# A change to a kernel

A Trainium2 kernel in Tile. Each change is traced through the code before it is run; then its result is given, and at the end why.

## The inputs

From the reference program:

~~~python
kernel_name = 'mk_gnn_resnorm_d1_gnn_r8_91c47e'
~~~

The reference program's inputs, by name, type and shape:

~~~text
x: float32 [6250, 128]
src: int32 [106250]
dst: int32 [106250]
edge_attr_64: float32 [106250, 64]
edge_weight: float32 [106250]
node_vec: float32 [6250]
L0_gnn_time_w: float32 [32]
L0_gnn_time_b: float32 [32]
L0_gnn_Wq1: float32 [128, 128]
L0_gnn_bq1: float32 [128]
L0_gnn_Wk1: float32 [128, 128]
L0_gnn_bk1: float32 [128]
L0_gnn_Wv1: float32 [128, 128]
L0_gnn_bv1: float32 [128]
L0_gnn_We1: float32 [96, 128]
L0_gnn_Ws1: float32 [128, 128]
L0_gnn_bs1: float32 [128]
L0_gnn_Wq2: float32 [128, 128]
L0_gnn_bq2: float32 [128]
L0_gnn_Wk2: float32 [128, 128]
L0_gnn_bk2: float32 [128]
L0_gnn_Wv2: float32 [128, 128]
L0_gnn_bv2: float32 [128]
L0_gnn_We2: float32 [96, 128]
L0_gnn_Ws2: float32 [128, 128]
L0_gnn_bs2: float32 [128]
L0_gnn_bn_g: float32 [128]
L0_gnn_bn_b: float32 [128]
~~~

## The kernel

This version passes the check below. Parts that the changes do not touch are left out, as marked.

~~~python
from contextlib import ExitStack
import concourse.bass as bass
import concourse.tile as tile
from concourse import mybir
from concourse._compat import with_exitstack
F32 = mybir.dt.float32
I32 = mybir.dt.int32
AF = mybir.ActivationFunctionType
OP = mybir.AluOpType
AX = mybir.AxisListType
P = 128
D = 128
H = 2
C = D // H
MSG = 64
TD = 32
ED = TD + MSG
GT = 4
GE = GT * P
LOG_GE = 9
RW = MSG + 3
# ... lines 22 to 34 left out
T = 8
CE = T * P
NN = P // H
NQ = 4
GN = NN // NQ
GH = P // NQ
QE = CE // NQ
NC = 104
NG = NQ * NC
EW = ED + 1
BITS = 8
PAD = 1 << 13
EC = ED + 2 * BITS
FW = 1 + D + EC
# ... lines 49 to 54 left out
def general(ctx: ExitStack, tc: tile.TileContext, x, src, dst, edge_attr_64, edge_weight, node_vec,
            time_w, time_b, conv1, conv2, bn_g, bn_b, out):
    nc = tc.nc
    N = x.shape[0]
    E = src.shape[0]
    NB = -(-N // P)
    NP = NB * P
    NF = N // P
    NR = N - NF * P
    EP = next(p for p in range(P, 0, -1) if E % p == 0)
    EC = E // EP
    G = E // GE + NB
    const = ctx.enter_context(tc.tile_pool(name="const", bufs=1))
    dram = ctx.enter_context(tc.tile_pool(name="dram", bufs=1, space=bass.MemoryType.DRAM))
# ... lines 69 to 78 left out
    ident = const.tile([P, P], F32, name="ident")
    nc.vector.tensor_scalar(ident, jp, 0.0, None, op0=OP.is_equal)
    before = const.tile([P, P], F32, name="before")
    nc.vector.tensor_scalar(before, jp, 0.0, None, op0=OP.is_gt)
# ... lines 83 to 90 left out
        nc.sync.dma_start(t, bass.AP(tensor=ap.tensor, offset=ap.offset, ap=[[0, P], [1, n]]))
# ... lines 92 to 102 left out
    ew = op.tile([EP, EC], F32, name="ew")
# ... lines 104 to 115 left out
    for c, w in ((1, conv1), (2, conv2)):
        wq = const.tile([P, D], F32, name=f"wq{c}")
# ... lines 118 to 126 left out
        bq = column(f"bq{c}", w["bq"])
# ... lines 128 to 136 left out
    step = RW * GT * (-(-64 // GT))
# ... lines 138 to 152 left out
    with tc.tile_pool(name="ow", bufs=2) as ow, tc.tile_pool(name="ops", bufs=1, space=bass.MemoryType.PSUM) as ops:
# ... lines 154 to 179 left out
        rows = const.tile([P, G], I32, name="rows")
        nc.vector.tensor_scalar(rows, blk, float(P), row, op0=OP.mult, op1=OP.add)
# ... lines 182 to 200 left out
    def project(c, b0, n, hT, kv_d, qt_d, work, psum):
        wq, bqs, wkvs, bkvs, _ = wt[c]
# ... lines 203 to 218 left out
    with tc.tile_pool(name="pw", bufs=2) as pw, tc.tile_pool(name="pps", bufs=2, space=bass.MemoryType.PSUM) as pps:
        for b0 in range(0, NB, 4):
            n = min(4, NB - b0)
            pt = pps.tile([P, GE], F32, name="pt")
# ... lines 223 to 228 left out
    ea3 = edge_attr_64.rearrange("(p j) d -> p j d", j=EC)
    with tc.tile_pool(name="rw", bufs=3) as rwp:
        for j0 in range(0, EC, ecols):
            js = slice(j0, j0 + ecols)
            r = rwp.tile([EP, ecols, RW], F32, name="r")
            nc.sync.dma_start(r[:, :, :MSG], ea3[:, js, :])
            nc.scalar.copy(r[:, :, MSG], ew[:, js])
            nc.scalar.copy(r[:, :, MSG + 1], srcf[:, js])
            nc.scalar.copy(r[:, :, MSG + 2], lo1[:, js])
            for j in range(ecols):
                s = nc.gpsimd.indirect_dma_start(
                    out=rec_d, out_offset=bass.IndirectOffsetOnAxis(ap=pos[:, j0 + j:j0 + j + 1], axis=0),
                    in_=r[:, j, :], in_offset=None)
                tc.declare_no_dep(s.ins, group="records", reason="each edge has a slot of its own")
# ... lines 243 to 246 left out
    def encode(r, kv, work):
        def t3(name):
            return work.tile([P, GT, TD], F32, name=name)
        shape = [P, GT, TD]
        rel = work.tile([P, GT], F32, name="rel")
        nc.vector.tensor_sub(rel, kv[:, :, 2 * D], r[:, :, ED])
        arg = t3("arg")
        nc.vector.tensor_mul(arg, rel[:, :, None].to_broadcast(shape), tw[:, None, :].to_broadcast(shape))
        nc.vector.tensor_add(arg, arg, tb[:, None, :].to_broadcast(shape))
        k = t3("turns")
        nc.vector.tensor_scalar(k, arg, INV_2PI, ROUND, op0=OP.mult, op1=OP.add)
        nc.vector.tensor_scalar(k, k, ROUND, None, op0=OP.subtract)
        for part in (PI_A, PI_B, PI_C):
            nc.vector.scalar_tensor_tensor(arg, k, -part, arg, op0=OP.mult, op1=OP.add)
        z = t3("z")
        nc.scalar.activation(z, arg, AF.Square)
# ... lines 263 to 266 left out
        nc.scalar.activation(r[:, :, :TD], h, AF.Copy, bias=COS[0])
    def conv(c, kv_d, qt_d, agg_d):
        we = wt[c][4]
        w = 2 * D + (c == 1)
        with ExitStack() as cs:
            load = cs.enter_context(tc.tile_pool(name=f"load{c}", bufs=3))
            work = cs.enter_context(tc.tile_pool(name=f"work{c}", bufs=3))
            state = cs.enter_context(tc.tile_pool(name=f"state{c}", bufs=2))
            p_tr = cs.enter_context(tc.tile_pool(name=f"p_tr{c}", bufs=3, space=bass.MemoryType.PSUM))
            p_s = cs.enter_context(tc.tile_pool(name=f"p_s{c}", bufs=2, space=bass.MemoryType.PSUM))
            p_pt = cs.enter_context(tc.tile_pool(name=f"p_pt{c}", bufs=2, space=bass.MemoryType.PSUM))
            p_av = cs.enter_context(tc.tile_pool(name=f"p_av{c}", bufs=1, space=bass.MemoryType.PSUM))
# ... lines 279 to 284 left out
            def front(g):
                rowsg = rows[:, g:g + 1]
                eat = load.tile([ED, GE], F32, name="eat")
                if c == 1:
                    r = load.tile([P, GT, TD + RW], F32, name="r")
                    nc.sync.dma_start(r[:, :, TD:], rec_d[g * GE:(g + 1) * GE, :].rearrange("(t p) d -> p t d", p=P))
                    nc.vector.tensor_copy(srcs[:, g, :], r[:, :, ED + 1])
                    nc.vector.tensor_copy(dloc[:, g, :], r[:, :, ED + 2])
                else:
                    nc.sync.dma_start(eat, eat_d[g])
                qt = load.tile([P, P], F32, name="qt")
                nc.gpsimd.indirect_dma_start(out=qt, out_offset=None, in_=qt_d,
                                             in_offset=bass.IndirectOffsetOnAxis(ap=rowsg, axis=0))
                kv = load.tile([P, GT, w], F32, name="kv")
                for t in range(GT):
                    nc.gpsimd.indirect_dma_start(out=kv[:, t, :], out_offset=None, in_=kv_d,
                                                 in_offset=bass.IndirectOffsetOnAxis(ap=srcs[:, g, t:t + 1], axis=0))
                if c == 1:
                    encode(r, kv, work)
                    pe = p_tr.tile([P, GE], F32, name="pe", tag="tr")
                    for t in range(GT):
                        nc.tensor.transpose(pe[:ED, t * P:(t + 1) * P], r[:, t, :ED], ident)
                    nc.scalar.copy(eat, pe[:ED])
# ... lines 308 to 311 left out
                kve = work.tile([P, GT, 2, D], F32, name="kve")
# ... lines 313 to 315 left out
                for t in range(GT):
                    nc.tensor.transpose(pk[:, t * P:(t + 1) * P], kve[:, t, 0, :], ident)
                kt = work.tile([P, GE], F32, name="kt")
                nc.scalar.copy(kt, pk)
                pd = p_tr.tile([P, GE], F32, name="pd", tag="tr")
                for t in range(GT):
                    nc.tensor.transpose(pd[:, t * P:(t + 1) * P], dloc[:, g, t:t + 1].to_broadcast([P, P]), ident)
                mask = work.tile([P, GE], F32, name="mask")
                nc.vector.tensor_scalar(mask, pd, row1, MASKED, op0=OP.not_equal, op1=OP.mult)
                return qt, kve, kt, mask
            def back(g, qt, kve, kt, mask):
                nonlocal m, den, acc
                rowsg = rows[:, g:g + 1]
                s = work.tile([P, H, GE], F32, name="s")
                top = work.tile([P, H], F32, name="top")
# ... lines 331 to 335 left out
                mp = work.tile([P, H], F32, name="mp")
# ... lines 337 to 339 left out
                neg = work.tile([P, H], F32, name="neg")
                nc.vector.tensor_scalar(neg, m, -1.0, None, op0=OP.mult)
                drop = work.tile([P, H], F32, name="drop")
                nc.vector.tensor_add(drop, mp, neg)
                keep = work.tile([P, H], F32, name="keep")
                nc.scalar.activation(keep, drop, AF.Exp)
                nc.vector.tensor_scalar(keep, keep, same[:, g:g + 1], None, op0=OP.mult)
                sums = work.tile([P, H], F32, name="sums")
                pv = p_av.tile([P, H, C], F32, name="pv")
                for h in range(H):
                    nc.scalar.activation(s[:, h, :], s[:, h, :], AF.Exp, bias=neg[:, h:h + 1],
                                         accum_out=sums[:, h:h + 1])
                    pp = p_pt.tile([P, GT, P], F32, name="pp")
                    for t in range(GT):
                        nc.tensor.transpose(pp[:, t, :], s[:, h, t * P:(t + 1) * P], ident)
                    pt = work.tile([P, GT, P], F32, name="pt")
                    nc.scalar.copy(pt, pp)
                    for t in range(GT):
                        nc.tensor.matmul(pv[:, h, :], pt[:, t, :], kve[:, t, 1, h * C:(h + 1) * C],
# ... lines 359 to 367 left out
                inv = work.tile([P, H], F32, name="inv")
                nc.vector.tensor_scalar(inv, den, 1e-30, None, op0=OP.max)
                nc.vector.reciprocal(inv, inv)
                res = work.tile([P, D], F32, name="res")
                nc.vector.tensor_mul(res.rearrange("p (h c) -> p h c", h=H), acc,
                                     inv[:, :, None].to_broadcast([P, H, C]))
                nc.gpsimd.indirect_dma_start(out=agg_d, out_offset=bass.IndirectOffsetOnAxis(ap=rowsg, axis=0),
# ... lines 375 to 380 left out
    with ExitStack() as bs:
        one = bs.enter_context(tc.tile_pool(name="bn1", bufs=1))
        pw = bs.enter_context(tc.tile_pool(name="bnw", bufs=2))
        pps = bs.enter_context(tc.tile_pool(name="bnp", bufs=2, space=bass.MemoryType.PSUM))
        hT = one.tile([P, NP], F32, name="hT")
        for b0 in range(0, NB, 4):
# ... lines 387 to 390 left out
            pt = pps.tile([P, GE], F32, name="pt")
            for i in range(n):
                nc.tensor.transpose(pt[:, i * P:(i + 1) * P], a[:, i, :], ident)
            nc.scalar.copy(hT[:, b0 * P:(b0 + n) * P], pt[:, :n * P])
# ... lines 395 to 407 left out
        for b0 in range(0, NB, 4):
            n = min(4, NB - b0)
            cols = slice(b0 * P, (b0 + n) * P)
            nc.scalar.activation(hT[:, cols], hT[:, cols], AF.Relu, bias=bnb, scale=scale)
            project(2, b0, n, hT[:, cols], kv2_d, qt2_d, pw, pps)
    conv(2, kv2_d, qt2_d, agg2_d)
    with tc.tile_pool(name="ln", bufs=2) as ln:
# ... lines 415 to 441 left out
def load_features(nc, pl, x, node_vec):
    N = x.shape[0]
    NF = N // P
    NR = N - NF * P
    rows = pl.rows = pl.hT[:, :NF * (1 + D)].rearrange("p (b d) -> p b d", d=1 + D)
    pl.cuts = list(zip(range(0, NF, 12), [*range(12, NF, 12), NF]))
    nc.sync.dma_start(pl.times, node_vec[:NF * P].rearrange("(p b) -> p b", b=NF))
    for i, (b0, b1) in enumerate(pl.cuts):
        nc.sync.dma_start(rows[:, b0:b1, 1:], x[:NF * P, :].rearrange("(p b) d -> p b d", b=NF)[:, b0:b1])
        if i == 0:
            nc.sync.dma_start(pl.rest[:NR, 1:], x[NF * P:N, :])
            nc.sync.dma_start(pl.rest[:NR, 0:1], node_vec[NF * P:N].rearrange("(p a) -> p a", a=1))
def pass_features(nc, pl, dram, N):
    NF = pl.rows.shape[1]
    pl.xv_d = dram.tile([N, 1 + D], F32, name="xv_d")
    to = pl.xv_d[:NF * P, :].rearrange("(p b) d -> p b d", b=NF)
    for i, (b0, b1) in enumerate(pl.cuts):
        nc.vector.tensor_copy(pl.rows[:, b0:b1, 0], pl.times[:, b0:b1])
        nc.sync.dma_start(to[:, b0:b1], pl.rows[:, b0:b1])
        if i == 0:
            nc.sync.dma_start(pl.xv_d[NF * P:N, :], pl.rest[:N - NF * P])
        yield
def room(nc, pl, const, c, w, brief=None):
# ... lines 465 to 476 stand in the diff
    eng.dma_start(t, ap.rearrange("(p a) -> p a", a=1))
    return t
def broadcast(nc, const, name, ap, n):
    t = const.tile([P, n], F32, name=name)
    nc.sync.dma_start(t, bass.AP(tensor=ap.tensor, offset=ap.offset, ap=[[0, P], [1, n]]))
    return t
def load_others(nc, pl, const, conv2, bn_g, bn_b):
    for i, (to, ap) in enumerate(pl.later):
        nc.sync.dma_start(to, ap)
        if i % 2:
            yield
    pl.bs2 = broadcast(nc, const, "fbs2", conv2["bs"], D)
    yield
    pl.bng = load_column(nc.sync, const, "fbng", bn_g)
    pl.bnb = load_column(nc.sync, const, "fbnb", bn_b)
    yield
def matrices(nc, pl, c, const, bank, brief=None):
    wq, wk, web, bq, bk = pl.raw[c]
    turned = []
    for i, w in enumerate((wq, wk, web)):
        pt = bank()
        nc.tensor.transpose(pt, w, pl.ident)
        t = (brief or const).tile([P, P], F32, name=f"ftr{c}{i}")
        if i < 2:
# ... lines 501 to 507 stand in the diff
    wqt, wkt, wett = turned
    for i, kt in enumerate((wkt, wett)):
        for h in range(H):
            r = slice(h * C, (h + 1) * C)
            pm = bank()
            nc.tensor.matmul(pm, wqt[r, :], kt[r, :], start=True, stop=True)
            a = const.tile([P, P], F32, name=f"fm{c}{h}{i}")
            nc.scalar.activation(a, pm, AF.Copy, scale=-1.0 / C ** 0.5)
            pb = bank()
            nc.tensor.matmul(pb[:, 0:1], kt[r, :], bq[r, :], start=True, stop=True)
            b = const.tile([P, 1], F32, name=f"fb{c}{h}{i}")
            nc.vector.tensor_scalar(b, pb[:, 0:1], -1.0 / C ** 0.5, None, op0=OP.mult)
            pl.mats[c].append((a, b))
            yield
    if c == 0:
        pl.mats[c].append((pl.ws[0], pl.bs1))
def codes(nc, pl, const, mw, bank):
    cn = mw.tile([P, P], F32, name="fcn")
    nc.vector.memset(cn, 0.0)
    bits = mw.tile([P, BITS], I32, name="fnbits")
    nc.vector.tensor_tensor(bits, pl.lanes.to_broadcast([P, BITS]), pl.bitm, OP.bitwise_and)
    nc.vector.tensor_scalar(cn[:, ED:ED + BITS], bits, 0.0, APART, op0=OP.not_equal, op1=OP.mult)
    nc.vector.tensor_scalar(cn[:, ED + BITS:EC], bits, 0.0, APART, op0=OP.is_equal, op1=OP.mult)
    pt = bank()
    nc.tensor.transpose(pt, cn, pl.ident)
    pl.code = const.tile([P, P], F32, name="fcode")
    nc.vector.tensor_copy(pl.code, pt)
def tables(nc, pl, c, fT, b0, work, bank):
    o = work.tile([P, GE, H, 2], F32, name="fo", tag="fo", bufs=1)
    for i, (a, b) in enumerate(pl.mats[c]):
        pg = bank()
        pl.step = nc.tensor.matmul(pg, a, fT, start=True, stop=True)
        if i == 2 * H:
            skip = work.tile([P, GE], F32, name="fskip", tag="fskip", bufs=1)
            nc.scalar.activation(skip, pg, AF.Identity, bias=b)
            nc.scalar.dma_start(pl.skip_d[:, b0 * GE:(b0 + 1) * GE], skip)
        elif i < H:
            nc.scalar.activation(o[:, :, i, 0], pg, AF.Identity, bias=b)
# ... lines 546 to 552 left out
def turn_features(nc, pl, mp, N):
    xT = pl.xT
    NF = pl.rows.shape[1]
    nc.vector.memset(xT[:, N:], 0.0)
    lanes = xT[:, :NF * P].rearrange("d (p b) -> d b p", b=NF)
    for b0 in range(0, NF, 4):
        n = min(4, NF - b0)
        px = mp.tile([P, 4, P], F32, name="fpx")
        for i in range(n):
            nc.tensor.transpose(px[:, i], pl.rows[:, b0 + i, 1:], pl.ident)
        eng = nc.scalar.copy if b0 // 4 % 2 else nc.vector.tensor_copy
        eng(lanes[:, b0:b0 + n], px[:, :n])
    if N > NF * P:
        px = mp.tile([P, 4, P], F32, name="fpx")
        nc.tensor.transpose(px[:, 0], pl.rest[:, 1:], pl.ident)
        nc.vector.tensor_copy(xT[:, NF * P:N], px[:, 0, :N - NF * P])
@with_exitstack
def ordered(ctx: ExitStack, tc: tile.TileContext, pl, x, dst, edge_attr_64, conv2, bn_g, bn_b, out):
    nc = tc.nc
    N = x.shape[0]
    E = dst.shape[0]
    NP = pl.NP
    hT = pl.hT
    ident, wv, web, tw, tb = pl.ident, pl.wv, pl.web, pl.tw, pl.tb
    const = ctx.enter_context(tc.tile_pool(name="fconst", bufs=1))
    dram = ctx.enter_context(tc.tile_pool(name="fdram", bufs=1, space=bass.MemoryType.DRAM))
    h_d = dram.tile([N + NN, D], F32, name="h_d")
    hn_d = dram.tile([N, D], F32, name="hn_d")
# ... lines 581 to 587 stand in the diff
        return max(0, N - GN * (NG - j)), min(N - GN if j % NQ else N - NN, GN * j)
    def window(k, g):
        if k == NC - 1:
            return range(2 * g - 3, 2 * g + 1)
        return range(max(2 * g - 1, 0 if k == 0 else -1), 2 * g + 2 + (k == g == 0))
    whole = (E - (NC - 1) * CE) // P
    qpi = const.tile([P, 1], F32, name="qpi")
    nc.vector.memset(qpi, HALF_PI)
    eps = const.tile([NN, 1], F32, name="feps")
    nc.vector.memset(eps, EPS)
    place_of = pl.place_of
    target = const.tile([P, NC], F32, name="ftarget")
    def targets():
        lane = const.tile([P, NQ], F32, name="flane")
        nc.vector.tensor_copy(lane[:, 0:1], pl.lanes)
        nc.vector.memset(lane[:, 1:2], 0.0)
        for i in range(1, NQ):
            nc.vector.tensor_scalar(lane[:, 2:3], lane[:, 0:1], GH * i - 0.5, -float(GH), op0=OP.is_gt, op1=OP.mult)
            nc.vector.tensor_add(lane[:, 1:2], lane[:, 1:2], lane[:, 2:3])
# ... lines 607 to 613 left out
        pg = pl.bank().rearrange("p (i c) -> p i c", c=P)
        for i in range(2):
            for q in range(NQ):
                nc.tensor.matmul(pg[q * GH:(q + 1) * GH, i, :NC], pl.ones[0:1, :GH], away[:, i, q], start=True, stop=True)
        none = const.tile([P, NC], F32, name="fnone")
        nc.vector.tensor_scalar(none, pg[:, 1, :NC], float(H), own, op0=OP.mult, op1=OP.is_le)
        nc.vector.tensor_scalar(target, pg[:, 0, :NC], float(H), own, op0=OP.mult, op1=OP.add)
        nc.vector.scalar_tensor_tensor(target, none, float(P), target, op0=OP.mult, op1=OP.add)
    AHEAD = 4
# ... lines 623 to 625 left out
    RAW = 6
    hidden = list(range(-(-N // GE)))
    def conv(c, extra, first_blocks=None):
        cs = ExitStack()
        load = cs.enter_context(tc.tile_pool(name=f"fload{c}", bufs=6 if c else AHEAD + 3))
        work = cs.enter_context(tc.tile_pool(name=f"fwork{c}", bufs=2))
        small = cs.enter_context(tc.tile_pool(name=f"fsmall{c}", bufs=3))
        p_tr = cs.enter_context(tc.tile_pool(name=f"fp_tr{c}", bufs=4, space=bass.MemoryType.PSUM))
        p_s = cs.enter_context(tc.tile_pool(name=f"fp_s{c}", bufs=2, space=bass.MemoryType.PSUM))
        p_a = cs.enter_context(tc.tile_pool(name=f"fp_a{c}", bufs=2, space=bass.MemoryType.PSUM))
        pl.bank = lambda: p_tr.tile([P, GE], F32, name="fpg", tag="tr")
        together = mybir.DependencyInfo(mybir.DependencyClass.Sync, mybir.DependencyReason.DATA)
        ets = [pl.xT[:EC, i * CE:(i + 1) * CE] for i in range(AHEAD + 2)]
        ch = {}
        outgoing = []
        def send(n=1):
            for _ in range(min(n, len(outgoing))):
                to, rows = outgoing.pop(0)
                nc.sync.dma_start(to, rows)
        groups = [slice(g * GH, (g + 1) * GH) for g in range(NQ)]
        done = []
        def fetch(k):
            s = ch[k] = Plan()
            s.behind = ch.get(k - 1)
            if c:
                send()
            s.nb = []
            for j in range(NQ * k, NQ * k + NQ):
# ... lines 654 to 668 stand in the diff
            if c == 0:
# ... lines 670 to 694 stand in the diff
                row = nc.gpsimd.indirect_dma_start(
                    out=f[:, t, (1 if c else 0):1 + D], out_offset=None, in_=(h_d[:N, :] if k < RAW else hn_d) if c else pl.xv_d,
                    in_offset=bass.IndirectOffsetOnAxis(ap=pl.srcs[:, t, k:k + 1], axis=0))
                if behind is not None:
                    tc.add_manual_dep(row.ins, behind.ins.name, together, reason="the row gathers of a chunk keep TensorE's pace")
                    behind = None
        shape = [P, T, TD]
        def lead(k):
            return 3 if c else AHEAD
        def yield_first(bring):
            if not c:
                bring(range(T))
                return
            bring(range(5))
            bring(range(5, T), pl.step)
            first_blocks()
        def hide(n):
            step = None
            for b0 in hidden[:n]:
                step = put_rows(hn_d, b0, *turned_rows(b0, small.tile([P, GE // P, P], F32, name="fhn", bufs=4)))
            del hidden[:n]
            return step
        args, turned = [], []
        def encode(k):
            s = ch[k]
            if not args:
                args.append(work.tile([P, 2, T, TD], F32, name="farg"))
            arg = args[0][:, len(args) - 1]
# ... lines 723 to 729 stand in the diff
            nc.vector.tensor_scalar(turn, turn, ROUND, ROUND, op0=OP.add, op1=OP.subtract)
            for part in (PI_A, PI_B, PI_C):
                nc.vector.scalar_tensor_tensor(arg, turn, -part, arg, op0=OP.mult, op1=OP.add)
            nc.vector.tensor_scalar(arg, arg, -3 * HALF_PI, HALF_PI, op0=OP.max, op1=OP.min)
# ... lines 734 to 746 stand in the diff
            if u == 0:
                s.ft = work.tile([P, CE], F32, name="fft")
                if c == 0:
# ... lines 750 to 756 stand in the diff
                nc.scalar.copy(s.ft[:, u * GE:(u + 1) * GE], px)
            if c:
# ... lines 759 to 765 stand in the diff
            return last
        def score(k):
            s = ch[k]
            n = len(window(k, 0)) * P
            s.ps = p_s.tile([P, GE], F32, name="fps")[:, :n]
            todo = []
            for g, r in enumerate(groups):
                tiles, at = window(k, g), 0
                for own in (False, True):
                    part = [t for t in tiles if (t >= 0) == own]
                    for i in range(2 if part else 0):
                        todo.append((at, g, r, s if own else s.behind, i, tiles.index(part[0]) * P, part[0] % T * P, len(part) * P))
                        at += len(part) * P
            steps = []
            for _, _, r, of, i, to, at, n in sorted(todo, key=lambda one: one[:2]):
                kd = EC if i else D
                steps.append(nc.tensor.matmul(s.ps[r, to:to + n], s.tab[:kd, r, i], (of.et if i else of.ft)[:kd, at:at + n],
                                              start=i == 0, stop=i == 1))
            half, step = steps[NQ - 1], steps[-1]
            return half, step
        def lowest(k):
            s = ch[k]
            low = small.tile([P, 1], F32, name="flow")
            nc.vector.tensor_reduce(low, s.ps, AX.X, OP.min)
            s.bias = small.tile([P, 1], F32, name="fm")
            nc.vector.tensor_scalar(s.bias, low, HIGHEST, None, op0=OP.min)
        def weigh(k):
            s = ch[k]
            s.s = work.tile([P, GE], F32, name="fs")
            nc.scalar.activation(s.s[:, :s.ps.shape[1]], s.ps, AF.Exp, bias=s.bias, scale=-1.0)
        def turn_weights(k):
            s = ch[k]
            s.pt = work.tile([P, GE], F32, name="fpt")
            n = len(window(k, 0))
            pp = p_tr.tile([P, GE], F32, name="fppt", tag="tr")
            for t in range(n):
                last = nc.tensor.transpose(pp[:, t * P:(t + 1) * P], s.s[:, t * P:(t + 1) * P], ident)
            nc.scalar.copy(s.pt[:, :n * P], pp[:, :n * P])
            return last
# ... lines 805 to 811 stand in the diff
            steps = []
            for t in range(n):
# ... lines 814 to 840 stand in the diff
        def product(k):
            po, at = ch[k].po, ch[k].at
            if c == 0:
                nc.tensor.matmul(po[:, 0], wv[c], at[:, 0], start=True, stop=False)
                nc.tensor.matmul(po[:, 0], web[c], at[:, 1], start=False, stop=True)
                return
            at = at.rearrange("p i (n h) -> p i n h", h=H)
            for h in range(H):
                r = slice(h * C, (h + 1) * C)
                nc.tensor.matmul(po[:NN, 0, r], at[:, 0, :, h], wv[c][:, r], start=True, stop=False)
                nc.tensor.matmul(po[:NN, 0, r], at[:, 1, :, h], web[c][:, r], start=False, stop=True)
        def finish(k):
            product(k)
            complete(k)
        def complete(k):
            s = ch.pop(k)
            po = s.po
            if c == 0:
                res = small.tile([P, NN], F32, name="fres")
                heads = po[:, 0].rearrange("p (n h) -> p n h", h=H)
                for h in range(H):
                    r = slice(h * C, (h + 1) * C)
                    nc.vector.tensor_add(res[r], heads[r, :, h], s.skip[r])
                if k == NC - 1:
                    send(len(outgoing))
                    nc.sync.dma_start(hT[:, N - NN:N], res)
                else:
                    outgoing.append((hT[:, bass.ds(s.nb[0], NN)], res))
                    send()
                if k == NC - 1:
                    pr = pl.bank()[:NN, :P]
                    nc.tensor.transpose(pr, res, ident)
                    rows = small.tile([NN, P], F32, name="fhl", bufs=1)
                    nc.vector.tensor_copy(rows, pr)
                    nc.sync.dma_start(h_d[N - NN:N, :], rows)
                return
            res = small.tile([NN, D], F32, name="fres")
            mean = small.tile([NN, 1], F32, name="fmean")
            nc.vector.scalar_tensor_tensor(res, po[:NN, 0], 1.0, s.r, op0=OP.mult, op1=OP.add, accum_out=mean)
            nc.vector.tensor_scalar(mean, mean, -1.0 / D, None, op0=OP.mult)
            off = small.tile([NN, 1], F32, name="foff")
            nc.vector.tensor_scalar(off, mean, ROOT, None, op0=OP.mult)
            var = small.tile([NN, 1], F32, name="fvar")
            sq = small.tile([NN, D], F32, name="fsq")
            nc.scalar.activation(sq, res, AF.Square, bias=off, scale=ROOT, accum_out=var)
            done.append((k, s.nb[0], res, mean, var))
        def store(j, at, res, mean, var):
            nc.scalar.activation(var, var, AF.Ln, bias=eps)
            nc.scalar.activation(var, var, AF.Exp, scale=-0.5)
            o = small.tile([NN, D], F32, name="fout", bufs=6)
            nc.vector.tensor_scalar(o, res, mean, var, op0=OP.add, op1=OP.mult)
            if j == NC - 1:
                outgoing.append((out[N - NN:N, :], o))
                return
            outgoing.append((out[bass.ds(at, NN), :], o))
# ... lines 896 to 898 left out
        with cs, tc.manual_schedule():
            ended = None
            for k in range(-lead(-NC), NC - 2 if c else NC + 3):
                def on(j):
                    return 0 <= j < NC
                coming = [j for j in range(k + lead(k - 1), k + lead(k) + 1) if on(j)]
                filling = c and k == -1
                def bring(rows, behind=None):
                    for j in coming:
                        gather(j, rows, behind)
# ... lines 909 to 912 left out
                elif not coming:
# ... lines 914 to 916 left out
                elif k < -1 and c:
                    for t in range(0, T, 2):
                        bring((t, t + 1), hide(1) if t else None)
                elif k < -1:
                    bring(range(T))
                elif not filling:
                    bring(range(1), ended)
                half, scored = score(k) if on(k) else (None, None)
                if k >= -1 and not filling:
                    bring((1,), half)
                if on(k - 3) and k <= SWITCH:
                    product(k - 3)
                step = turn_weights(k - 1) if on(k - 1) else None
                if k >= -1 and not filling:
                    bring((2,), step)
                place()
                if on(k - 2):
# ... lines 934 to 937 left out
                if on(k):
                    lowest(k)
                if on(k - 3) and k <= SWITCH:
                    complete(k - 3)
                elif not c:
                    send()
                if on(k - 2):
                    step = finish_turn(k - 2)
                if k >= -1 and not filling:
                    bring((3,), step)
                step = turn_in(k + 1, 0) if on(k + 1) else None
                if k >= -1:
                    bring(range(5) if filling else (4,), step)
                if on(k):
                    weigh(k)
                step = turn_in(k + 1, 1) if on(k + 1) else None
                if k >= -1:
                    bring((5,), step)
                if not c:
                    send()
                for j in (k + 2, k + 3):
                    if c == 0 and on(j) and encoded(j) == k:
                        encode(j)
                        if not SINGLE <= j < LATE:
                            sine()
                if k >= 0:
                    at_round[0] = k
                    if c and hidden:
                        hide(4 if k == 0 else 3)
                    else:
                        pull(extra, (3 if k == 3 else 2) if c and k < 6 else 2 if k < 4 or k > 96 else 1)
                if len(args) == 3:
                    sine()
                if on(k - 2) and k >= SWITCH:
# ... lines 972 to 983 stand in the diff
                if k >= -1:
                    for t, step in zip((6, 7), steps):
# ... lines 986 to 993 stand in the diff
                    send(len(outgoing))
                score(last - 1)
                turn_weights(last - 2)
                divide(last - 3)
                lowest(last - 1)
# ... lines 999 to 1012 stand in the diff
                turn_in(last, 1)
                score(last)
                divide(last - 1)
                finish_turn(last - 1)
                lowest(last)
                weigh(last)
                turn_weights(last)
                finish(last - 1)
                put()
                gather_sums(last)
                divide(last)
                finish_turn(last)
                finish(last)
            at_round[0] = 2 * NC
            for _ in extra:
                pass
            for rows in done:
                store(*rows)
            send(len(outgoing))
    NT = NP // GE
    with tc.tile_pool(name="fpw", bufs=2) as pw:
        with tc.tile_pool(name="ftp", bufs=3, space=bass.MemoryType.PSUM) as mp, tc.manual_schedule():
            turn_features(nc, pl, mp, N)
        def pass_rows(b0):
            r0 = b0 * GE
            n = min(GE, N - r0)
            rows = turned_rows(b0)
            nc.vector.bn_stats(stats[:, b0], hT[:, r0:r0 + n])
            yield
            put_rows(h_d, b0, *rows)
            yield
        def turned_rows(b0, rows=None):
            r0 = b0 * GE
            n = -(-min(GE, N - r0) // P)
            pt = pl.bank().rearrange("p (b d) -> p b d", d=P)
            for i in range(n):
                step = nc.tensor.transpose(pt[:, i], hT[:, r0 + i * P:r0 + (i + 1) * P], ident)
            if rows is None:
                rows = pw.tile([P, GE // P, P], F32, name="fhr", bufs=2)
            nc.vector.tensor_copy(rows[:, :n], pt[:, :n])
            return rows, step
        def put_rows(to, b0, rows, step):
# ... lines 1055 to 1057 left out
            if full:
                nc.sync.dma_start(to[r0:r0 + full * P, :].rearrange("(b p) d -> p b d", p=P), rows[:, :full])
            left = n - full * P
            for a, b in ((0, left // 16 * 16), (left // 16 * 16, left)):
                if a < b:
                    nc.sync.dma_start(to[r0 + full * P + a:r0 + full * P + b, :], rows[a:b, full])
            return step
        def rest():
            def second():
                yield from load_others(nc, pl, const, conv2, bn_g, bn_b)
                yield from matrices(nc, pl, 1, const, lambda: pl.bank()[:, :P])
# ... lines 1069 to 1071 left out
            for b0 in range(1, NT):
                yield from tables(nc, pl, 0, xT[:, b0 * GE:(b0 + 1) * GE], b0, pw, lambda: pl.bank())
# ... lines 1074 to 1078 left out
            ends = [b0 for b0, k in enumerate(needs) if k == NC - 2]
            for b0, k in enumerate(needs):
                while at_round[0] < 3 + k:
                    yield
                if b0 in ends:
                    put_rows(h_d, b0, *turned_rows(b0))
# ... lines 1085 to 1104 left out
        def residual(b0):
# ... lines 1106 to 1115 left out
            pg = pl.bank().rearrange("p (b d) -> p b d", d=D)
# ... lines 1117 to 1121 left out
        def block(b0):
            res = residual(b0)
            next(res)
            yield from tables(nc, pl, 1, hT[:, b0 * GE:(b0 + 1) * GE], b0, pw, lambda: pl.bank())
            next(res, None)
            yield
        def relu(b0):
            r = slice(b0 * GE, (b0 + 1) * GE)
            nc.scalar.activation(hT[:, r], hT[:, r], AF.Relu, bias=shift, scale=scale)
# ... lines 1131 to 1135 left out
        with tc.tile_pool(name="fpp2", bufs=3, space=bass.MemoryType.PSUM) as pp, tc.manual_schedule():
            pl.bank = lambda: pp.tile([P, GE], F32, name="fpg")
# ... lines 1138 to 1143 left out
            for i, col in enumerate((scale, shift)):
                nc.vector.tensor_scalar(diag[:, i], ident, col, None, op0=OP.mult)
# ... lines 1146 to 1154 left out
def tile_gnn_resnorm(ctx: ExitStack, tc: tile.TileContext, x, src, dst, edge_attr_64, edge_weight, node_vec,
                     time_w, time_b, conv1, conv2, bn_g, bn_b, out):
    nc = tc.nc
    N = x.shape[0]
    E = src.shape[0]
    keep = ctx.enter_context(tc.tile_pool(name="keep", bufs=1))
    made = ctx.enter_context(tc.tile_pool(name="made", bufs=1, space=bass.MemoryType.DRAM))
# ... lines 1162 to 1164 left out
    with tc.tile_pool(name="plan", bufs=1) as pl, tc.tile_pool(name="planw", bufs=2) as mw, \
            tc.tile_pool(name="planp", bufs=2, space=bass.MemoryType.PSUM) as pp, tc.manual_schedule():
        left = E - (NC - 1) * CE
        NP = got.NP = -(-(N + NN) // GE) * GE
# ... lines 1169 to 1173 left out
        got.raw, got.web, got.ws, got.mats = {}, {}, {}, ([], [])
        got.tab_d = [made.tile([P, NP, H, 2], F32, name=f"tab{c}_d") for c in (0, 1)]
        got.skip_d = made.tile([P, NP], F32, name="skip_d")
        drows = pl.tile([NC, CE + 1], I32, name="drows")
        nc.gpsimd.memset(drows[96:, left:], PAD)
        srows = pl.tile([NC, CE], I32, name="srows")
        nc.gpsimd.memset(srows[96:, left:], 0)
        erows = pl.tile([NC, CE], F32, name="erows")
        nc.gpsimd.memset(erows[96:, left:], 0.0)
        def rows(eng, to, flat, n, parts=((0, 96), (96, NC - 1)), end=None):
            for r0, r1 in parts:
                eng.dma_start(to[r0:r1], bass.AP(tensor=flat.tensor, offset=flat.offset + r0 * CE, ap=[[CE, r1 - r0], [1, n]]))
            if end or end is None and len(parts) > 1:
                eng.dma_start(to[NC - 1:, :left], flat[(NC - 1) * CE:].rearrange("(a e) -> a e", a=1))
        for eng, r0, r1 in ((nc.sync, 0, 48), (nc.scalar, 48, 96), (nc.scalar, 96, NC - 1)):
            rows(eng, srows, src, CE, ((r0, r1),))
        rows(nc.scalar, srows, src, CE, (), True)
        rows(nc.scalar, drows, dst, CE + 1)
        tail = pl.tile([1, 2, NQ], I32, name="tail")
        for i, at in enumerate((-3 * P - 1, P)):
            nc.scalar.dma_start(tail[:, i, :NQ - i], bass.AP(tensor=dst.tensor, offset=dst.offset + (NC - 1) * CE + at,
                                                             ap=[[1, 1], [QE, NQ - i]]))
        load_features(nc, got, x, node_vec)
        for to, ap in room(nc, got, keep, 0, conv1, pl):
# ... lines 1198 to 1205 left out
        bitm = got.bitm = keep.tile([P, BITS], I32, name="fbitm")
        nc.gpsimd.memset(bitm[:, 0:1], PAD)
        for i in range(1, BITS):
# ... lines 1209 to 1212 left out
        ident = got.ident = keep.tile([P, P], F32, name="fident")
        nc.vector.tensor_scalar(ident, jpp, 0.0, None, op0=OP.is_equal)
# ... lines 1215 to 1217 left out
        nc.vector.memset(most, float(GN))
        def bank():
# ... lines 1220 to 1222 left out
        srcs = got.srcs = keep.tile([P, T, NC], I32, name="fsrcs")
        ew = got.ew = keep.tile([P, T, NC], F32, name="few")
        dsts = got.dsts = keep.tile([P, T, NC], I32, name="fdsts")
        def columns(t, to):
            if t.dtype != F32:
                f = mw.tile([NC, CE], F32, name="rowf")
                nc.vector.tensor_copy(f, t[:, :CE])
                t = f
            for t0 in range(0, T, 4):
                pt = pp.tile([P, 4, NC], F32, name="fpx")
                for i in range(4):
                    nc.tensor.transpose(pt[:, i], t[:, (t0 + i) * P:(t0 + i + 1) * P], ident[:NC, :NC])
                nc.vector.tensor_copy(to[:, t0:t0 + 4], pt)
# ... lines 1236 to 1242 left out
        px = pp.tile([1, NQ, P], F32, name="ppick", bufs=1)
        py = pp.tile([1, NQ, P], F32, name="ppick2", bufs=1)
        for i in range(NQ):
            nc.tensor.matmul(px[:, i, :NC], picked[:, i:i + 1], ident[:NC, :NC], start=True, stop=True)
        for i in range(NQ):
            nc.tensor.matmul(py[:, i, :NC], picked[:, NQ + i:NQ + i + 1], ident[:NC, :NC], start=True, stop=True)
# ... lines 1249 to 1255 left out
        at = starts.rearrange("a c i -> a (c i)")
# ... lines 1257 to 1278 left out
        for i, (of, limit, op) in enumerate(((nbf[:, first - 1:first], N - NN - GN - 0.5, OP.is_lt),
                                             (nbf[:, first - NQ:first - NQ + 1], N - NN + 0.5, OP.is_gt),
                                             (nbf[:, first - 1:first], N - GN + 0.5, OP.is_gt),
                                             (at[:, first:first + 1], N - NN - 0.5, OP.is_lt))):
# ... lines 1283 to 1305 left out
        pt = wide()
# ... lines 1307 to 1324 left out
def launch_program(arrays):
# ... lines 1326 to 1329 left out
    for name, a in arrays.items():
        a = np.ascontiguousarray(a)
        given[f"in_{name}"] = a
        args[name] = nc.dram_tensor(f"in_{name}", a.shape, mybir.dt.from_np(a.dtype), kind="ExternalInput").ap()
# ... lines 1334 to 1344 left out
~~~

## The check

Each version is built for the chip and then run in the instruction-level simulator with its race detector on. The run must end, and the outputs must be finite and agree with the reference within bounds. A version can fail by a data race, a semaphore race, a deadlock, NaN or inf, wrong values, a read of memory that it has not written, or a refusal by the build. The simulator fills memory that was never written with NaN and refuses most reads of bytes that still belong to an earlier tile. Tile gives a tile its slot at its first write; tiles of one tag take their slots in the order in which the code first writes them, while other ready work may be reordered; a deadlock over slots is found when the kernel is built. The race detector takes semaphore waits and drains, with what follows from them, as order. Queue order serves between TensorE's matmuls and transposes, except in the row-tile case below; on another engine it does not order a compute instruction's write after an earlier compute instruction's read, whatever the distance. It also counts as data races, when nothing orders them, two engines on one PSUM bank and 32-partition quadrant, reads included; two matmuls from different row tiles of one tiling mode into one bank and quadrant; and two Pool instructions in which different Q7 cores both read or both write the same 16 partitions, the cores being counted from each operand's start partition. A wait on an engine's compute instruction covers its earlier compute instructions. Most reads of SBUF or PSUM bytes last written under another tensor's name are refused, padding included.

## Change 1, to the kernel above

~~~diff
--- before.py
+++ after.py
@@ -465,12 +465,12 @@
     wq, wk = ((brief or const).tile([P, D], F32, name=f"{name}{c}") for name in ("fwq", "fwk"))
     web, ws = (const.tile([P, D], F32, name=f"{name}{c}") for name in ("fwe", "fws"))
     bq, bk = (const.tile([P, 1], F32, name=f"{name}{c}") for name in ("fbq", "fbk"))
-    nc.gpsimd.memset(web[:32], 0.0)
+    nc.gpsimd.memset(web[ED:], 0.0)
     pl.raw[c] = (wq, wk, web, bq, bk)
     pl.web[c] = web
     pl.ws[c] = ws
-    return ((wq, w["Wq"]), (wk, w["Wk"]), (web[P - EW:P - 1], w["We"]), (bq, w["bq"].rearrange("(p a) -> p a", a=1)),
-            (bk, w["bk"].rearrange("(p a) -> p a", a=1)), (web[P - 1:], w["bv"].rearrange("(a d) -> a d", a=1)),
+    return ((wq, w["Wq"]), (wk, w["Wk"]), (web[:ED], w["We"]), (bq, w["bq"].rearrange("(p a) -> p a", a=1)),
+            (bk, w["bk"].rearrange("(p a) -> p a", a=1)), (web[ED:EW], w["bv"].rearrange("(a d) -> a d", a=1)),
             (ws, w["Ws"]))
 def load_column(eng, const, name, ap):
     t = const.tile([P, 1], F32, name=name)
@@ -501,7 +501,7 @@
             nc.scalar.copy(t, pt)
         else:
             nc.vector.memset(t, 0.0)
-            nc.vector.tensor_copy(t[:, :ED], pt[:, P - EW:P - 1])
+            nc.vector.tensor_copy(t[:, :ED], pt[:, :ED])
             nc.vector.tensor_copy(t[:, ED:EW], bk)
         turned.append(t)
         yield
@@ -581,7 +581,7 @@
     at_round = [0]
     stats = const.tile([P, -(-N // GE), 6], F32, name="fstats")
     res_d = dram.tile([NP, D], F32, name="res_d")
-    enc_d = dram.tile([NC, P, T * TD], F32, name="enc_d")
+    ea_d = dram.tile([NC, P, T * EC], F32, name="ea_d")
     et_d = dram.tile([NC, EC, CE], F32, name="et_d")
     xT = pl.xT = const.tile([P, NP], F32, name="fxT")
     def bounds(j):
@@ -654,15 +654,21 @@
                 lo, hi = bounds(j)
                 s.nb.append(lo if lo == hi else N - GN * (NG - j) if j >= NG - NQ else
                             nc.sync.value_load(pl.nbs[0:1, j:j + 1], min_val=lo, max_val=hi))
-            s.f = f = load.tile([P, T, FW], F32, name="ff")
-            attr = slice(1 + D + TD, D + EW)
-            if k < NC - 1:
-                nc.sync.dma_start(f[:, :, attr], edge_attr_64[k * CE:(k + 1) * CE, :].rearrange("(t p) d -> p t d", p=P))
+            s.f = load.tile([P, T * FW], F32, name="ff")
+            s.e = s.f[:, :T * EC].rearrange("p (t d) -> p t d", d=EC)
+            s.x = s.f[:, T * EC:].rearrange("p (t d) -> p t d", d=1 + D)
+            attr = slice(TD, ED)
+            if k == NC - 1:
+                nc.vector.memset(s.x[:, whole:], 0.0)
+            if c:
+                nc.sync.dma_start(s.f[:, :T * EC], ea_d[k])
+            elif k < NC - 1:
+                nc.sync.dma_start(s.e[:, :, attr], edge_attr_64[k * CE:(k + 1) * CE, :].rearrange("(t p) d -> p t d", p=P))
             else:
                 e0 = k * CE + whole * P
-                nc.vector.memset(f[:, whole:], 0.0)
-                nc.sync.dma_start(f[:, :whole, attr], edge_attr_64[k * CE:e0, :].rearrange("(t p) d -> p t d", p=P))
-                nc.sync.dma_start(f[:E - e0, whole, attr], edge_attr_64[e0:, :])
+                nc.vector.memset(s.e[:, whole:], 0.0)
+                nc.sync.dma_start(s.e[:, :whole, attr], edge_attr_64[k * CE:e0, :].rearrange("(t p) d -> p t d", p=P))
+                nc.sync.dma_start(s.e[:E - e0, whole, attr], edge_attr_64[e0:, :])
             s.tab = load.tile([P, NN * H, 2], F32, name="ftab")
             for g, r in enumerate(groups):
                 nc.sync.dma_start(s.tab[:, r], pl.tab_d[c][:, bass.ds(s.nb[g], GN)].rearrange("p n h w -> p (n h) w"))
@@ -670,25 +676,20 @@
                 s.skip = load.tile([P, NN], F32, name="fsk", bufs=AHEAD + 4)
                 nc.sync.dma_start(s.skip, pl.skip_d[:, bass.ds(s.nb[0], NN)])
             if c:
-                s.z = load.tile([P, T, TD], F32, name="fz", bufs=AHEAD)
-                nc.sync.dma_start(s.z, enc_d[k].rearrange("p (t d) -> p t d", d=TD))
                 s.et = ets[k % len(ets)]
                 nc.sync.dma_start(s.et, et_d[k])
                 s.r = load.tile([NN, D], F32, name="fr", bufs=7)
                 nc.sync.dma_start(s.r, res_d[bass.ds(s.nb[0], NN), :])
                 send()
         def mark(k):
-            f = ch[k].f
-            if c:
-                nc.vector.memset(f[:, :, D + EW:1 + D + EW], 1.0)
-                return
+            e = ch[k].e
             bits = small.tile([P, T, BITS], I32, name="fbits")
             nc.vector.tensor_tensor(bits, pl.dsts[:, :, k:k + 1].to_broadcast([P, T, BITS]),
                                     pl.bitm[:, None, :].to_broadcast([P, T, BITS]), OP.bitwise_and)
-            nc.vector.tensor_scalar(f[:, :, D + EW:D + EW + BITS], bits, 0.0, None, op0=OP.is_equal)
-            nc.vector.tensor_scalar(f[:, :, D + EW + BITS:], bits, float(NN), None, op0=OP.min)
+            nc.vector.tensor_scalar(e[:, :, ED:ED + BITS], bits, 0.0, None, op0=OP.is_equal)
+            nc.vector.tensor_scalar(e[:, :, ED + BITS:], bits, float(NN), None, op0=OP.min)
         def gather(k, rows, behind=None):
-            f = ch[k].f
+            f = ch[k].x
             for t in rows:
                 if k == NC - 1 and t > whole:
                     continue
@@ -723,7 +724,7 @@
             args.append(k)
             rel = work.tile([P, T], F32, name="frel")
             turn = work.tile(shape, F32, name="fturns")
-            nc.vector.tensor_sub(rel, s.f[:, :, 0], pl.ew[:, :, k])
+            nc.vector.tensor_sub(rel, s.x[:, :, 0], pl.ew[:, :, k])
             nc.vector.tensor_mul(arg, rel[:, :, None].to_broadcast(shape), tw[:, None, :].to_broadcast(shape))
             nc.vector.tensor_add(arg, arg, tb[:, None, :].to_broadcast(shape))
             nc.vector.tensor_scalar(turn, arg, INV_2PI, 0.25, op0=OP.mult, op1=OP.add)
@@ -734,13 +735,12 @@
         def sine():
             arg, *of = args
             args.clear()
-            z = work.tile([P, 2, T, TD], F32, name="fzs")
-            nc.scalar.activation(z[:, :len(of)], arg[:, :len(of)], AF.Sin, bias=qpi)
-            turned.extend((k, z[:, i]) for i, k in enumerate(of))
+            for i, k in enumerate(of):
+                nc.scalar.activation(ch[k].e[:, :, :TD], arg[:, i], AF.Sin, bias=qpi)
+            turned.extend(of)
         def place():
-            for k, z in turned:
-                nc.vector.tensor_copy(ch[k].f[:, :, 1 + D:1 + D + TD], z)
-                nc.sync.dma_start(enc_d[k].rearrange("p (t d) -> p t d", d=TD), z)
+            for k in turned:
+                nc.sync.dma_start(ea_d[k], ch[k].f[:, :T * EC])
             turned.clear()
         def turn_in(k, u):
             s = ch[k]
@@ -750,7 +750,7 @@
                     s.et = work.tile([EC, CE], F32, name="fet")
             px = p_tr.tile([P, GE], F32, name="fpx", tag="tr")
             for t in range(4):
-                last = nc.tensor.transpose(px[:, t * P:(t + 1) * P], s.f[:, u * 4 + t, 1:1 + D], ident)
+                last = nc.tensor.transpose(px[:, t * P:(t + 1) * P], s.x[:, u * 4 + t, 1:], ident)
             if c and k < RAW:
                 nc.scalar.activation(s.ft[:, u * GE:(u + 1) * GE], px, AF.Relu, bias=pl.shift, scale=pl.scale)
             else:
@@ -759,7 +759,7 @@
                 return last
             pe = p_tr.tile([P, GE], F32, name="fpe", tag="tr")
             for t in range(4):
-                last = nc.tensor.transpose(pe[:EC, t * P:(t + 1) * P], s.f[:, u * 4 + t, 1 + D:], ident)
+                last = nc.tensor.transpose(pe[:EC, t * P:(t + 1) * P], s.e[:, u * 4 + t], ident)
             nc.scalar.copy(s.et[:, u * GE:(u + 1) * GE], pe[:EC])
             if u:
                 nc.sync.dma_start(et_d[k], s.et)
@@ -805,7 +805,7 @@
         def gather_sums(k):
             s = ch[k]
             bank = p_a.tile([P, 2, 2 * P], F32, name="fpa")
-            s.pa = bank[:, 0, :D + EW]
+            s.pa = bank[:, 0]
             s.po = bank[:, 1].rearrange("p (i n) -> p i n", i=2)
             tiles = [window(k, g) for g in range(NQ)]
             n = len(tiles[0])
@@ -814,27 +814,31 @@
                 for g, r in enumerate(groups):
                     i = tiles[g][t]
                     f = (s if i >= 0 else s.behind).f
-                    steps.append(nc.tensor.matmul(s.pa[r], s.pt[:, t * P + g * GH:t * P + (g + 1) * GH],
-                                                  f[:, i % T, 1:1 + D + EW], start=t == 0, stop=t == n - 1))
+                    at = i % T * EC
+                    both = bass.AP(tensor=f.tensor, offset=f.offset + at,
+                                   ap=[f.ap[0], [T * EC + i % T * (1 + D) + 1 - at, 2], [1, D]])
+                    steps.append(nc.tensor.matmul(s.pa[r].rearrange("p (a d) -> p a d", a=2),
+                                                  s.pt[:, t * P + g * GH:t * P + (g + 1) * GH], both,
+                                                  start=t == 0, stop=t == n - 1))
             return steps[3], steps[7], steps[-1]
         def divide(k):
             s = ch[k]
             inv = small.tile([P, 1], F32, name="finv")
-            nc.vector.tensor_scalar(inv, s.pa[:, D + ED:], 1e-30, None, op0=OP.max)
+            nc.vector.tensor_scalar(inv, s.pa[:, ED:EW], 1e-30, None, op0=OP.max)
             nc.vector.reciprocal(inv, inv)
-            s.a = small.tile([P, D + EW], F32, name="fa", bufs=2)
+            s.a = small.tile([P, 2 * P], F32, name="fa", bufs=2)
             nc.vector.tensor_scalar(s.a, s.pa, inv, None, op0=OP.mult)
             s.sel = small.tile([P, P], F32, name="fsel", bufs=2)
             nc.vector.tensor_scalar(s.sel, place_of, target[:, k:k + 1], None, op0=OP.is_equal)
         def normalise(k):
-            rows = ch[k].f[:, :, 1:1 + D]
+            rows = ch[k].x[:, :, 1:]
             for i, op in enumerate((OP.mult, OP.add)):
                 nc.vector.tensor_tensor(rows, rows, pl.spread[:, None, i].to_broadcast([P, T, D]), op)
             nc.vector.tensor_scalar(rows, rows, 0.0, None, op0=OP.max)
         def finish_turn(k):
             s = ch[k]
-            nc.tensor.matmul(s.po[:, 0], s.a[:, :D], s.sel, start=True, stop=True)
-            step = nc.tensor.matmul(s.po[:, 1], s.a[:, EW:], s.sel, start=True, stop=True)
+            nc.tensor.matmul(s.po[:, 0], s.a[:, P:], s.sel, start=True, stop=True)
+            step = nc.tensor.matmul(s.po[:, 1], s.a[:, :P], s.sel, start=True, stop=True)
             s.at = small.tile([P, 2, P], F32, name="fat", bufs=2)
             nc.vector.tensor_copy(s.at, s.po)
             return step
@@ -972,12 +976,10 @@
                     finish(k - 2)
                 elif not c:
                     send()
-                if on(k + 2):
-                    mark(k + 2)
-                if c and on(k):
-                    if k < RAW:
-                        normalise(k)
-                    nc.vector.tensor_copy(ch[k].f[:, :, 1 + D:1 + D + TD], ch[k].z)
+                if c == 0 and on(k + 3):
+                    mark(k + 3)
+                if c and on(k) and k < RAW:
+                    normalise(k)
                 while done:
                     store(*done.pop(0))
                 *steps, ended = gather_sums(k - 1) if on(k - 1) else (None, None, None)
@@ -986,8 +988,6 @@
                         bring((t,), step)
             if c:
                 last = NC - 1
-                def attributes(k):
-                    nc.vector.tensor_copy(ch[k].f[:, :, 1 + D:1 + D + TD], ch[k].z)
                 def put():
                     while done:
                         store(*done.pop(0))
@@ -999,14 +999,12 @@
                 weigh(last - 1)
                 finish_turn(last - 3)
                 turn_in(last, 0)
-                attributes(last - 1)
                 finish(last - 3)
                 put()
                 gather_sums(last - 2)
                 turn_weights(last - 1)
                 divide(last - 2)
                 finish_turn(last - 2)
-                attributes(last)
                 gather_sums(last - 1)
                 finish(last - 2)
                 put()
~~~

### Trace

1. The hunks in order.
- `room`: `We` moves to `web[:96]`, `bv` to `web[96:97]`, the memset to `web[96:]`.
- `matrices`: copies `pt[:, :ED]`.
- `enc_d` becomes `ea_d`, [104, 128, 896].
- `fetch`: tag `ff` is flat, [128, 8·241 = 1928]; `s.e` is columns 0..895 (8×112), `s.x` is 896..1927 (8×129). Layer 2 loads `ea_d[k]` whole; `fz` goes.
- `mark`: bits move to `e[..., 96:112]`; the layer-2 memset of 1.0 goes.
- `gather`, `encode`, `turn_in`, `normalise`: use the new views.
- `sine`: ScalarE writes `e[:, :, :32]` directly; `fzs` goes.
- `place`: stores `f[:, :896]` to `ea_d[k]`.
- `gather_sums`, `divide`, `finish_turn`: `pa` is 256 wide, attributes first; the moving operand is the hand-built `both`.
- Main loop: `mark(k + 3)` for layer 1 only; the `z` copies and `attributes` go.

2. `web` and `matrices`. `memset(web[96:])` covers 32 partitions from a quadrant start. The `bv` DMA overwrites row 96 under the same tile, so Tile orders the two writes. All 128 rows are written: 0..95 `We`, 96 `bv`, 97..127 zero. After the transpose, `pt[:, :96]` is `We` turned, which is what the old columns 31..126 held.

3. Positions of the bits. Old row: `D + EW` = 225 = 1 + 128 + 96, which is offset 96 in the 112-wide edge part, and the second half starts at offset 104. New: `ED:ED + BITS` = 96:104 and `ED + BITS:` = 104:112. The `et` transposes therefore see the same column order.

Offset 96 is `is_equal 0` of `dst & PAD`, since `bitm[:, 0:1]` is `PAD`. It is 1 for a real edge and 0 for a padded one, so it serves as the denominator column. Layer 2 now receives it through `ea_d` instead of the memset. Padded edges count 0 there instead of 1, as they already did in layer 1.

4. The operand `both`. For i%T = t, block 0 starts at 112t and the step is 896 + 129t + 1 − 112t = 897 + 17t.
- t = 0: columns 0..127 and 897..1024.
- t = 3: columns 336..463 and 1284..1411 = 896 + 387 + 1.
- t = 7: columns 784..911 and 1800..1927, ending on the last column of the tile.

The largest step is 1016 elements, which fits 16 bits. The Trainium skill, "SBUF — State Buffer", states that later dims step along the partition, and these stay within the row. The output is 256 fp32, the first half of the 2 KiB `fpa` bank; `po` keeps the second half.

5. The overrun of block 0. It is 128 wide over a 112-wide row, so 16 extra columns are read. For t < 7 they are `e[t + 1, 0:16]`, the sine values of the next tile. For t = 7, columns 896..911 are `x[0, 0:16]`, and column 896 is `x[:, 0, 0]`, the time column. Is every such byte written under this tile?

6. Layer 1, column 896. `gather` writes `f[:, t, (1 if c else 0):1 + D]`, and with c = 0 this starts at column 0 from `xv_d`. Column 896 is written. The overrun lands in `pa[:, 112:128]` and is multiplied by `web` rows 112..127, which are zero. Finite values times zero add nothing.

7. Layer 2, column 896. With c = 1 the gather starts at column 1 of each `x` row. `dma_start(s.f[:, :T * EC], ea_d[k])` stops at column 895. `normalise` touches `x[:, :, 1:]` only. `memset(s.x[:, whole:], 0.0)` runs only for k = 103, and reaches row 0 only if `whole` is 0. The old operand began at `1:`, so it never read a time column. No printed line writes column 896 in layer 2.

8. Is tile 7 read? For k = 0, `window(0, 3)` = range(5, 8) includes 7, so `gather_sums(0)` issues `both` with t = 7 on chunk 0. For middle chunks, `window(k, 0)` = range(−1, 2), and −1 % 8 = 7 on `s.behind`. Every chunk except the last is therefore read at column 896.

In `fload1` those bytes were never written under the current `ff` tile. They hold an earlier pool's tile or nothing, and on slot reuse they still belong to an earlier owner. The check refuses most reads of bytes last written under another name, padding included. Layer 1 and its neighbours fill SBUF heavily, so an earlier owner is the likely state.

9. Does layer 1 fail earlier? `place` now reads all of `e`: the sine values, the attributes and the bits. `mark(k + 3)` runs near the end of round k, after `encode` and `sine` in that round and before the `place()` of round k + 1.

`encode(j)` takes j ≤ k + 3, so a chunk turned in round k was marked by the end of round k. This holds for chunk 0 too: the loop starts at −4 or earlier, and round −3 marks chunk 0 while encoding it at the earliest.

`mark` needs `ch[k + 3]`, and the lead of 4 puts that fetch at round k − 1 or k. The fetch call itself is in lines left out, as is `encoded`.

10. The order of `sine` against readers. `turn_in(k + 1, u)` reads `e`, which was written by `sine` in an earlier round; before, `place` supplied it one step later still, so the data now arrives no later. ScalarE, VectorE and DMA write disjoint columns of one SBUF tile, tracked by Tile. `both` is built on `f.tensor`, so its reads fall under the same tile.

11. The last chunk. In layer 1, `memset(s.e[:, whole:])` and `memset(s.x[:, whole:])` precede the partial DMAs, so all of `e` is written before it is stored to `ea_d[103]`. `window(103, 3)` = range(3, 7) stops at tile 6, whose overrun is `e[7, 0:16]`, written by `sine`. Layer 2 reads `ea_d[k]` after the store through the tracked DRAM tile.

12. `divide` and `finish_turn`. The denominator is `pa[:, 96:97]`. `a[:, 128:]` holds the features and goes to `po[:, 0]` against `wv`. `a[:, :128]` holds attributes and goes against `web`: rows 0..95 `We`, row 96 `bv` times 1, the rest zero. The pairing matches. SBUF shrinks overall, as `fz` and `fzs` go while `fa` grows by 31 columns.

13. Weighing. Layer 1 and the weight layout close on printed lines. The fault is in layer 2: the first `gather_sums(0)` matmul with t = 7 reads column 896 of `ff`, which `(1 if c else 0)` leaves unwritten. It occurs on every schedule. A build refusal of the 3-D operand is possible but unsupported by any printed line. The forecast is a refused read of memory not written under this tile.

Verdict before the run: it reads memory that it has not written, or goes out of bounds (chance of passing: 6 in 100).

### Result

The version read memory that it had not written, or went out of bounds.

~~~text
RuntimeError: Attempt to read data for sbuf tensor ff_18347 (id: 1991) accessed memory that's potentially conflicting with
  - ff_16862 (line 657, id: 1807)
~~~

## Trying a fix

Steps 7 and 8 found this fault. `ff_18347` would be the reading chunk and `ff_16862`, also of line 657, the slot's likely earlier owner. The repair must write column 896, `x[:, 0, 0]`, in every layer-2 chunk; the removed layer-2 `mark(k + 2)` stood at a proven place.

~~~diff
--- before.py
+++ after.py
@@ -979,4 +979,6 @@
                 if c == 0 and on(k + 3):
                     mark(k + 3)
+                if c and on(k + 2):
+                    nc.vector.memset(ch[k + 2].x[:, 0, 0:1], 0.0)
                 if c and on(k) and k < RAW:
                     normalise(k)
~~~

Rounds -2 to 101 of layer 2 clear column 896 for chunks 0 to 103, each before its first sum, and the zero meets a zero row of `web`. No space is added, and VectorE had a memset of the same chunk at this place before the change, so a new deadlock is unlikely. What remains is a second fault that the refused read hid, in the late rounds or the values of layer 2. Chance of passing: 85 in 100.

The patched version passed the check.

The pass confirms that column 896 was the only unwritten read the check met, and that the memset at the old place of `mark(k + 2)` brings no deadlock; the patched version was not run on a chip. The patch cures the fault and keeps the whole change, at one small VectorE write per chunk. "in every layer-2 chunk" asks too much: `window(103, 3)` ends at tile 6, so chunk 103 needs none.

## Why change 1 failed

The deciding rule is the check's: most reads of bytes last written under another tensor's name are refused, padding included, and a zero weight in a later matmul does not excuse one. The original kernel left the same column unwritten in layer 2, but its operand began at `1:` of each row and ended inside that row, so no matmul reached a time column.

On a chip (not run), column 896 feeds `pa[:, 112]`, which meets the zero row 112 of `web`. Finite leftovers would vanish and NaN or inf would not; the code does not settle what every slot holds.

The trace in hindsight. Steps 5, 7 and 8 decided it: the 16-column overrun, the gather that skips column 896 when c = 1, and `window(0, 3)` = range(5, 8) reaching tile 7.

The result settles two doubts: the build accepted the 3-D operand, and the bytes had an earlier owner. Step 8's "an earlier owner is the likely state" was a guess. Step 10's "disjoint columns" does not hold for chunk 103, where `memset(s.e[:, whole:], 0.0)` covers columns that the DMA, `sine` and `mark` write again; Tile orders those writes within the tile. Step 9 rested on left-out lines, the fetch call and `encoded`; the patched version passes with `mark`, `place` and layer 1's rounds unchanged.

To carry over. When a hand-built access pattern reads wider than the row it addresses and relies on zero weights for the excess, list the overrun columns of every row, the last one included. Find their writer under the current tile for each value of a layer switch such as `c`.
